# A change to a kernel

A Trainium2 kernel in raw Bass. Each change is traced through the code before it is run; then its result is given, and at the end why.

## The inputs

From the reference program:

~~~python
kernel_name = 'mk_conv_attn_hybrid_d4_conv_nchw256_880e36'
~~~

The reference program's inputs, by name, type and shape:

~~~text
x: float32 [2, 256, 48, 48]
L0_conv_ln_g: float32 [256]
L0_conv_ln_b: float32 [256]
L0_conv_pos_scale: float32 [1]
L0_conv_in_proj_w: float32 [1024, 256]
L0_conv_out_proj_w: float32 [256, 512]
L0_conv_conv_w_f: float32 [512, 4]
L0_conv_conv_b_f: float32 [512]
L0_conv_xproj_w_f: float32 [48, 512]
L0_conv_dtproj_w_f: float32 [512, 16]
L0_conv_dtproj_b_f: float32 [512]
L0_conv_A_log_f: float32 [512, 16]
L0_conv_D_f: float32 [512]
L0_conv_conv_w_b: float32 [512, 4]
L0_conv_conv_b_b: float32 [512]
L0_conv_xproj_w_b: float32 [48, 512]
L0_conv_dtproj_w_b: float32 [512, 16]
L0_conv_dtproj_b_b: float32 [512]
L0_conv_A_log_b: float32 [512, 16]
L0_conv_D_b: float32 [512]
L1_conv_Wqkv: float32 [256, 768]
L1_conv_bqkv: float32 [768]
L1_conv_dw_w: float32 [256, 1, 3, 3]
L1_conv_dw_b: float32 [256]
L1_conv_Wproj: float32 [256, 256]
L1_conv_bproj: float32 [256]
L1_conv_bn1_g: float32 [256]
L1_conv_bn1_b: float32 [256]
L1_conv_bn1_m: float32 [256]
L1_conv_bn1_v: float32 [256]
L1_conv_alpha1: float32 [1]
L1_conv_Wfc1: float32 [256, 2048]
L1_conv_bfc1: float32 [2048]
L1_conv_Wfc2: float32 [2048, 256]
L1_conv_bfc2: float32 [256]
L1_conv_bn2_g: float32 [256]
L1_conv_bn2_b: float32 [256]
L1_conv_bn2_m: float32 [256]
L1_conv_bn2_v: float32 [256]
L1_conv_alpha2: float32 [1]
L2_attn_W_embed: float32 [3, 768, 256]
L2_attn_b_embed: float32 [3, 768]
L2_attn_W_out: float32 [256, 768]
L2_attn_b_out: float32 [256]
L2_ffn_W_gat: float32 [256, 16]
L2_ffn_att_src: float32 [4, 4]
L2_ffn_att_dst: float32 [4, 4]
L2_ffn_b_gat: float32 [16]
L2_ffn_ln_gamma: float32 [16]
L2_ffn_ln_beta: float32 [16]
L2_ffn_W1: float32 [4, 256, 512]
L2_ffn_b1: float32 [4, 512]
L2_ffn_W2: float32 [4, 512, 256]
L2_ffn_b2: float32 [4, 256]
L2_ffn_edge_index: int32 [2, 1048576]
L3_attn_q_weight: float32 [256, 256]
L3_ffn_gate_w: float32 [256, 8]
L3_ffn_gate_b: float32 [8]
L3_ffn_w1: float32 [8, 256, 1024]
L3_ffn_b1: float32 [8, 1024]
L3_ffn_w2: float32 [8, 1024, 256]
L3_ffn_b2: float32 [8, 256]
~~~

## The kernel

This version passes the check below. Parts that the changes do not touch are left out, as marked.

~~~python
import concourse.bass as bass
from concourse import mybir
from contextlib import ExitStack
import numpy as np
F32 = mybir.dt.float32
I32 = mybir.dt.int32
I16 = mybir.dt.int16
BF16 = mybir.dt.bfloat16
ALU = mybir.AluOpType
ACT = mybir.ActivationFunctionType
AX = mybir.AxisListType
P = 128
NB = 2
# ... lines 14 to 16 left out
L = HW * HW
M = NB * L
T = 384
NT = L // T
# ... lines 21 to 31 left out
def sems(nc, ctx, *names):
    return [ctx.enter_context(nc.semaphore(n)) for n in names]
# ... lines 34 to 36 left out
        def _(sp):
            for s in used:
                sp.sem_clear(s)
# ... lines 40 to 57 left out
def norm_image(nc, k, b, eps, N=None):
    DEEP = 3
    TT = T // P
    N = k.N if N is None else N
    with ExitStack() as ctx:
# ... lines 63 to 65 left out
        used = sems(nc, ctx, "x_summed", "mean_ready", "centered", "squared", "sq_summed", "var_ready", "rooted",
                    "inverted", "spread", "normalized")
        x_summed, mean_ready, centered, squared, sq_summed, var_ready, rooted, inverted, spread, normalized = used
# ... lines 69 to 160 left out
def mamba(nc, k, A):
    with ExitStack() as ctx:
        def sb(name, shape, dt=F32):
            return ctx.enter_context(nc.sbuf_tensor(k.name(name), shape, dt))
# ... lines 165 to 184 left out
        used = sems(nc, ctx, "pos_in", "params", "pos_done", "a_exp", "padded", "pad_out")
# ... lines 186 to 217 left out
            def _(dve):
                dve.memset(w.neg1[:], -1.0)
                dve.wait_ge(pos_in, 48)
                for c in range(KC):
                    dve.wait_ge(pos_done, c + 1)
                    for b in range(NB):
                        n = k.X[:, c, b * L:(b + 1) * L]
                        dve.scalar_tensor_tensor(n, n, gb[:, c, 0:1], pos[:, c, :], ALU.mult, ALU.add)
            @block.gpsimd
            def _(pool):
                pool.memset(w.pad[:], 0.0).then_inc(padded, 1)
                pool.wait_ge(params, 160)
                for d in range(2):
                    for j in range(JD):
                        pool.tensor_scalar(w.ddiag[:, d, j, :], k.ident[:], w.vec[:, d, j, 1:2], None, ALU.mult)
            @block.sync
            def _(sp):
                sp.wait_ge(padded, 1)
                for b in range(NB):
                    sp.dma_start(k.xi_dram[b, :, :, L:L + HALO], w.pad[:]).then_inc(pad_out, 16)
                sp.wait_ge(pad_out, 16 * NB)
        fresh(nc, used)
def mamba_chunks(nc, ctx, k, A, w):
    def sb(name, shape, dt=F32):
        return ctx.enter_context(nc.sbuf_tensor(k.name(name), shape, dt))
# ... lines 243 to 252 left out
    V = sb("V", [P, 2, T])
# ... lines 254 to 260 left out
    PS = k.PS
# ... lines 262 to 269 left out
    used = sems(nc, ctx, "da_done", "dbu_done", "h_done", "hc_done", "g_done", "acc_done", "y_taken",
                "dt_ready", "dt_abs", "dt_base", "dt_e", "dt_ln", "dt_v", "dt_v1", "u_done", "u_floor", "w_done", "dt_done",
                "du_done", "xi_ready", "xi_in", "xi_stored", "xi_loaded", "halo_clear", "cd_in", "cv_ready", "xc_done",
                "cv_exp", "sg_ln", "sg_done", "xs_done", "pj_ready", "pj_done", "pj_stored", "z_ready", "z_raw",
                "z_exp", "z_ln", "z_sg", "z_done", "o_ready", "o_added", "xr_in", "yf_stored0", "yf_stored1",
                "yf_in0", "yf_in1", "b_in0", "b_in1", "b_in2", "b_in3", "c_in0", "c_in1", "c_in2", "c_in3")
# ... lines 276 to 856 left out
    used = sems(nc, ctx, "hid_ready", "hid_done", "hid_used", "sum_ready", "sum_used", "sum_added")
# ... lines 858 to 910 left out
        def _(pool):
            pool.sem_inc(sum_added, 1)
            with pool.Fori(0, NT) as c:
                pool.wait_ge(sum_used, c + 1 + 2)
                pool.sem_inc(k.turns, 1)
                last_pool(pool, c).then_inc(sum_added, 1)
        @block.sync
        def _(sp):
            beside.move(sp)
        @block.vector
        def _(dve):
            beside.pack(dve)
    fresh(nc, used)
def linear_attention_block(nc, k, A, b):
    with ExitStack() as ctx:
        def sb(name, shape, dt=F32):
            return ctx.enter_context(nc.sbuf_tensor(k.name(name), shape, dt))
# ... lines 928 to 938 left out
        with ExitStack() as own:
            def sbo(name, shape, dt=F32):
                return own.enter_context(nc.sbuf_tensor(k.name(name), shape, dt))
# ... lines 942 to 1007 left out
                def _(pe):
                    pe.wait_ge(mv_done, 1)
                    pe.matmul(k.PS[:, 0, 0:2 * KC], k.group_w[:], mv[:].rearrange("p i s -> p (i s)"),
                              start=True, stop=True).then_inc(mg_ready, 1)
                @block.scalar
                def _(act):
                    act.wait_ge(l1_loaded, 112)
                    for w in range(2):
                        act.activation(sq[:, :, w], vec[:, :, BN + 4 * w + 3], ACT.Sqrt, bias=k.eps5[:])
                        act.activation(sq[:, :, 2 + w], vec[:, :, BN + 4 * w + 3], ACT.Sqrt, bias=k.eps5[:])
                    act.wait_ge(vg_done, 1)
                    act.activation(g[:, :, 3], g[:, :, 2], ACT.Sqrt, bias=k.eps5[:]).then_inc(root_done, 1)
                @block.gpsimd
                def _(pool):
                    pool.memset(IMG[:], 0.0)
                    pool.wait_ge(l1_loaded, 112)
                    for t in range(TAPS * TAPS):
                        pool.tensor_scalar(dwd[:, t, :], k.ident[:], dw[:, 1, t:t + 1], None, ALU.mult)
# ... lines 1026 to 1180 left out
S = L // 3
ST = S // P
S2 = S // 2
def softmax_attention(nc, k, A, b):
    norm_image(nc, k, b, k.eps5)
    with ExitStack() as ctx:
        def sb(name, shape, dt=F32):
            return ctx.enter_context(nc.sbuf_tensor(k.name(name), shape, dt))
# ... lines 1189 to 1200 left out
        used = sems(nc, ctx, "l2_loaded", "xv_ready", "xv_done")
# ... lines 1202 to 1204 left out
            def _(sp):
                sp.dma_start(w_o[:], A["l2_w_out"]).then_inc(l2_loaded, 16)
                sp.dma_start(b_o[:], A["l2_b_out"]).then_inc(l2_loaded, 16)
                sp.wait_ge(l2_loaded, 32)
            @block.tensor
            def _(pe):
                for t in range(ST):
                    if t >= 2:
                        pe.wait_ge(xv_done, t - 1)
                    for i in range(KC):
                        mm = pe.transpose(k.PS[:, t % 2, i * P:(i + 1) * P], k.N[:, i, 2 * S + t * P:2 * S + (t + 1) * P],
                                          k.ident[:])
                    mm.then_inc(xv_ready, 1)
            @block.vector
            def _(dve):
                for t in range(ST):
                    dve.wait_ge(xv_ready, t + 1)
                    dve.tensor_copy(XV[:, t, :], k.PS[:, t % 2, 0:C]).then_inc(xv_done, 1)
        fresh(nc, used)
        used = sems(nc, ctx, "head_loaded", "e_placed", "ww_ready", "ww_done", "r_ready", "r_done", "s_ready", "max_done",
                    "exp_done", "p_done", "pt_ready", "pt_done", "av_ready", "av_done", "out_ready")
# ... lines 1226 to 1230 left out
                def _(sp):
                    sp.dma_start(w_e[:, :, 0:C], A["l2_w_e"][bass.ds(h, 1)].rearrange("o p i n -> (o p) i n")).then_inc(head_loaded, 16)
                    sp.dma_start(b_e[:], A["l2_b_e"][bass.ds(h, 1)].rearrange("o p i -> (o p) i")).then_inc(head_loaded, 16)
                    sp.wait_ge(head_loaded, 32)
# ... lines 1235 to 1345 left out
TM = M // P
EDGES = 1048576
EC = EDGES // P
EH = EC // 2
SHIFT_BITS = 13
# ... lines 1351 to 1354 left out
HC_ = 16
NU = 2
BW = 1024
BH = BW // NU
NBLK = EC // BW
WIDE = 4
LAST_H = BH - GC * HC_
SPOTS = 2 * (LAST_H // HC_)
# ... lines 1363 to 1381 stand in the diff
            return ctx.enter_context(nc.sbuf_tensor(k.name(name), shape, dt))
        self.k, self.edges, self.h = k, edges, h
        self.V, self.DSTS = sb("V", [P, EH]), sb("dsts", [P, EH])
        self.D, self.D2, self.MV = (sb(n, [P, EH], I16) for n in ("D", "D2", "MV"))
        self.used = sems(nc, ctx, "edges_in", "packed", "edges_out")
        self.edges_in, self.packed, self.edges_out = self.used
    def move(self, sp):
        for dst, w in ((self.V, 0), (self.DSTS, 1)):
            src = self.edges[w].rearrange("(p c) -> p c", p=P)[:, bass.ds(self.h * EH, EH)]
            sp.dma_start(dst[:], src).then_inc(self.edges_in, 16)
        sp.wait_ge(self.packed, 1)
        sp.dma_start(self.k.edges_dram[:, bass.ds(self.h * EH, EH)], self.V[:]).then_inc(self.edges_out, 16)
        sp.wait_ge(self.edges_out, 16)
    def pack(self, dve):
        V, DSTS, D, D2, MV = self.V, self.DSTS, self.D, self.D2, self.MV
        dve.wait_ge(self.edges_in, 32)
        dve.tensor_scalar(MV[:], DSTS[:], float(M), None, ALU.is_ge)
        dve.tensor_scalar(V[:], V[:], float(M - 1), None, ALU.min)
        dve.drain()
        dve.tensor_tensor_scan(D[:], MV[:], MV[:], 0.0, ALU.add, ALU.max)
        dve.tensor_scalar(DSTS[:], DSTS[:], SHIFT_BITS, None, ALU.arith_shift_left)
# ... lines 1403 to 1410 left out
def split_block(nc, k, blk, held, g):
    with ExitStack() as ctx:
        def sb(name, shape, dt=I32):
            return ctx.enter_context(nc.sbuf_tensor(k.name(name), shape, dt))
        VB = sb("VB", [P, BW])
        S_, T_, X_ = (sb(n, [P, BW]) for n in ("S_", "T_", "X_"))
        LIVE, LAST, LOF, HIF, CH_ = (sb(n, [P, BW], F32) for n in ("LIVE", "LAST", "LOF", "HIFb", "CHb"))
        LOB, HIB = (sb(n, [P, BW], BF16) for n in ("LOB", "HIB"))
        D, D2, MV = (sb(n, [P, BW], I16) for n in ("Db", "D2b", "MVb"))
        IDX = sb("IDX", [P, 2, BW])
        DIG = sb("DIG", [P, 2, BW], F32)
        lim = sb("lim", [P, 3], F32)
        used = sems(nc, ctx, "block_in", "last_done", "count_done", "count_row", "lists_done", "lists_out")
        block_in, last_done, count_done, count_row, lists_done, lists_out = used
        def digits(dve, V, lo, hi):
# ... lines 1426 to 1435 left out
        with nc.Block() as block:
            @block.sync
            def _(sp):
                with sp.If(held > 0):
                    for h in range(NU):
                        sp.dma_start(VB[:, h * BH:(h + 1) * BH], k.edges_dram[:, bass.ds(blk * BH + h * EH, BH)])\
                          .then_inc(block_in, 16)
                    sp.wait_ge(last_done, 1)
                    sp.dma_start(k.last_dram[0][:, bass.ds(blk * BW, BW)], LOB[:]).then_inc(lists_out, 16)
# ... lines 1445 to 1451 left out
            def _(dve):
                with dve.If(held > 0):
# ... lines 1454 to 1470 left out
                    dve.drain().then_inc(last_done, 1)
# ... lines 1472 to 1475 left out
                    dve.tensor_scalar(lim[:, NU:NU + 1], D[:, BW - 1:BW], -1.0, float(BW), ALU.mult, ALU.add).then_inc(count_done, 1)
# ... lines 1477 to 1487 left out
                    dve.wait_ge(count_row, 1)
                    dve.tensor_reduce(g.most[:, 0:1], k.PS[0:1, 1, 0:P], AX.X, ALU.max)
                    dve.drain()
                    dve.tensor_copy(g.most_b[:, bass.ds(blk, 1)], g.most[:]).then_inc(lists_done, 1)
            @block.tensor
            def _(pe):
                with pe.If(held > 0):
                    pe.wait_ge(count_done, 1)
                    pe.matmul(k.PS[0:1, 1, 0:P], lim[:, NU:NU + 1], k.ident[:], start=True, stop=True).then_inc(count_row, 1)
        fresh(nc, used)
def split_edges(nc, k, A, g):
    with ExitStack() as own:
        g.left = own.enter_context(nc.sbuf_tensor("left", [P, NU], F32))
        g.iota_b = own.enter_context(nc.sbuf_tensor("iota_b", [P, BW], F32))
        g.ahead = own.enter_context(nc.sbuf_tensor("ahead", [1, NBLK], F32))
        used = sems(nc, own, "cnt_row")
        (cnt_row,) = used
        with nc.Block() as block:
            @block.sync
            def _(sp):
                sp.dma_start(g.iota_b[:], A["c_iota"].broadcast_to([P, BW])).then_inc(g.iota_in, 16)
                for dst, name in ((g.w1, "l2_w1"), (g.w2, "l2_w2"), (g.b1, "l2_b1"), (g.b2, "l2_b2")):
                    sp.dma_start(dst[:], A[name]).then_inc(g.w_loaded, 16)
            @block.tensor
            def _(pe):
                for h in range(NU):
                    mm = pe.matmul(k.PS[0:1, 0, h * P:(h + 1) * P], k.cnt[:, h:h + 1], k.ident[:], start=True, stop=True)
                mm.then_inc(cnt_row, 1)
            @block.vector
            def _(dve):
                dve.tensor_copy(g.left[:], k.cnt[:])
                dve.wait_ge(cnt_row, 1)
                dve.tensor_reduce(g.most[:], k.PS[0:1, 0, 0:NU * P], AX.X, ALU.max)
                dve.wait_ge(g.iota_in, 16)
                dve.drain()
                dve.tensor_copy(g.iota_h[:], g.iota_b[:, 0:P].rearrange("p (n o) -> p n o", o=1).broadcast_to([P, P, HC_]))
                dve.tensor_scalar(g.ahead[:], g.iota_b[0:1, 0:NBLK], -float(BH), g.most[:], ALU.mult, ALU.add)
                dve.drain()
                dve.tensor_scalar(g.ahead[:], g.ahead[:], 0.0, float(BH), ALU.max, ALU.min)
                dve.drain()
# ... lines 1528 to 1535 stand in the diff
    TT = T // P
    NG = NB * NT
    with ExitStack() as ctx:
        def sb(name, shape, dt=F32):
            return ctx.enter_context(nc.sbuf_tensor(k.name(name), shape, dt))
        xs = sb("xs", [P, DEEP, T])
# ... lines 1542 to 1551 stand in the diff
                for s in range(NG + 2):
                    if s < NG:
                        if s >= DEEP:
                            pool.wait_ge(mean_ready, s - DEEP + 1)
                        pool.tensor_tensor(xs[:, s % DEEP, :], k.X[:, 0, s * T:(s + 1) * T], k.X[:, 1, s * T:(s + 1) * T],
# ... lines 1557 to 1563 left out
            def _(pe):
                for s in range(NG + 3):
                    if s < NG:
                        pe.wait_ge(x_summed, s + 1)
                        if s >= DEEP:
                            pe.wait_ge(centered, s - DEEP + 1)
                        pe.matmul(k.PS[:, s % DEEP, :T], k.mean_w[:], xs[:, s % DEEP, :], start=True, stop=True)\
                          .then_inc(mean_ready, 1)
                    if 1 <= s <= NG:
                        v = s - 1
                        pe.wait_ge(sq_summed, v + 1)
                        if v >= DEEP:
                            pe.wait_ge(normalized, v - DEEP + 1)
# ... lines 1577 to 1580 left out
                    if 2 <= s <= NG + 1:
                        v = s - 2
                        pe.wait_ge(inverted, v + 1)
                        for t in range(TT):
                            mm = pe.matmul(k.PS[:, DEEP + v % DEEP, P + t * P:2 * P + t * P],
                                           rstd[:, v % DEEP, t:t + 1].broadcast_to([P, P]), k.ident[:],
                                           start=True, stop=True)
                        mm.then_inc(spread, 1)
                    if s >= 3:
                        v = s - 3
                        b, c = v // NT, v % NT
                        pe.wait_ge(normalized, v + 1)
                        for t in range(TT):
                            at = v * T + t * P
                            for i in range(KC):
                                mm = pe.matmul(k.PS[:, 6 + b, (c * TT + t) * HE:(c * TT + t + 1) * HE],
# ... lines 1597 to 1602 stand in the diff
                    if s < NG:
                        act.wait_ge(centered, s + 1)
                        if s >= DEEP:
                            act.wait_ge(var_ready, s - DEEP + 1)
                        act.activation(sq[:, s % DEEP, :, :], g.NN[:, :, s * T:(s + 1) * T], ACT.Square)\
                           .then_inc(squared, 1)
                    if s >= 1:
                        v = s - 1
                        act.wait_ge(var_ready, v + 1)
                        if v >= DEEP:
                            act.wait_ge(spread, v - DEEP + 1)
                        act.activation(rstd[:, v % DEEP, :], k.PS[:, DEEP + v % DEEP, 0:TT], ACT.Sqrt, bias=k.eps5[:])\
# ... lines 1615 to 1626 stand in the diff
                    h = k.PS[:, 6 + b, 0:LT * HE].rearrange("p (t f) -> p t f", f=HE)
                    for w in range(2):
                        att = g.att[:, w, :].rearrange("p (o f) -> p o f", o=1).broadcast_to([P, LT, HE])
                        if b:
                            dve.wait_ge(h_scaled, 2 * b)
# ... lines 1632 to 1634 left out
                    for w in range(2):
                        dst = (g.GS if w == 0 else g.GD)[:, at, 0:E2]
                        dve.tensor_reduce(dst, tmp[:, w, :, :].rearrange("p t (h e) -> p t h e", e=E2), AX.X, ALU.add)\
                           .then_inc(h_scaled, 1)
                    dve.drain().then_inc(gs_done, 1)
                for s in range(NG + 2):
                    if s < NG:
                        dve.wait_ge(mean_ready, s + 1)
                        mean = k.PS[:, s % DEEP, :T].rearrange("p (o t) -> p o t", o=1).broadcast_to([P, KC, T])
                        dve.tensor_tensor(g.NN[:, :, s * T:(s + 1) * T], k.X[:, :, s * T:(s + 1) * T], mean, ALU.subtract)\
                           .then_inc(centered, 1)
                    if 1 <= s <= NG:
                        v = s - 1
                        dve.wait_ge(rooted, v + 1)
                        dve.reciprocal(rstd[:, v % DEEP, :], rstd[:, v % DEEP, :]).then_inc(inverted, 1)
                    if s >= 2:
                        v = s - 2
                        dve.wait_ge(spread, v + 1)
                        root = k.PS[:, DEEP + v % DEEP, P:P + T].rearrange("p (o t) -> p o t", o=1)\
# ... lines 1654 to 1662 stand in the diff
        g = Core()
        def keep(name, shape, dt=F32):
            return top.enter_context(nc.sbuf_tensor(k.name(name), shape, dt))
        g.most = keep("most", [1, 1])
        g.most_b = keep("most_b", [1, NBLK], I32)
        g.held_b = keep("held_b", [1, NBLK], I32)
        g.iota_h = keep("iota_h", [P, P, HC_], BF16)
        g.NN = keep("NN", [P, KC, M])
        g.w1 = keep("w1g", [P, KC, E2 * F2])
        g.w2 = keep("w2g", [P, NM, C])
# ... lines 1673 to 1679 stand in the diff
            g.GS = sbo("GS", [P, TM, ROW])
            g.GD = sbo("GD", [P, TM, 2 * E2])
            g.w_gat = sbo("w_gat", [P, KC, HE])
# ... lines 1683 to 1687 left out
            with nc.Block() as block:
                @block.sync
                def _(sp):
                    sp.dma_start(g.w_gat[:], A["l2_w_gat"]).then_inc(used[0], 16)
                    sp.dma_start(g.att[:], A["l2_att"].broadcast_to([P, 2, HE])).then_inc(used[0], 16)
                    sp.dma_start(g.rows[:], A["l2_g_rows"].broadcast_to([P, 3, HE])).then_inc(used[0], 16)
# ... lines 1694 to 1700 stand in the diff
        gated_experts(nc, k, A, g)
def graph_tables(nc, k, g):
    with ExitStack() as ctx:
        def sb(name, shape, dt=F32):
            return ctx.enter_context(nc.sbuf_tensor(k.name(name), shape, dt))
        pm = sb("pm", [P, 2, E2])
        U = sb("U", [P, TM, E2])
        used = sems(nc, ctx, "part_max", "all_max", "table_done", "self_done", "tables_out")
# ... lines 1709 to 1711 left out
        with nc.Block() as block:
            @block.vector
            def _(dve):
                dve.tensor_reduce(pm[:, 0, :], g.GS[:, :, 0:E2].rearrange("p t h -> p h t"), AX.X, ALU.max)\
# ... lines 1716 to 1728 left out
                dve.tensor_tensor(g.SELF[:], g.SELF[:], U[:], ALU.subtract).then_inc(table_done, 1)
            @block.gpsimd
            def _(pool):
                pool.wait_ge(part_max, 1)
                pool.partition_all_reduce(pm[:, 1, :], pm[:, 0, :], P, bass.bass_isa.ReduceOp.max).then_inc(all_max, 1)
            @block.scalar
            def _(act):
                act.wait_ge(table_done, 1)
                act.activation(g.SELF[:], g.SELF[:], ACT.Exp).then_inc(self_done, 1)
            @block.sync
            def _(sp):
                sp.wait_ge(table_done, 1)
                sp.dma_start(k.dst_dram.rearrange("(t p) f -> p t f", p=P), g.GD[:]).then_inc(tables_out, 16)
                sp.wait_ge(tables_out, 16)
                sp.wait_ge(g.s_out, 16 * NB)
        fresh(nc, used)
def edge_sums(nc, k, g):
# ... lines 1746 to 1748 left out
            def _(pe):
                pe.matmul(k.PS[:, 0, 0:TM], k.zeros[:, 0:P], k.zeros[:, 0:TM], start=start, stop=not start)
                for n in range(2):
                    pe.matmul(k.PS[:, 4 + n, 0:HI * ROW], k.zeros[:, 0:P], k.zeros[:, 0:HI * ROW], start=start, stop=not start)
    zeroes(True)
    with nc.Fori(0, NBLK) as blk:
        longest = nc.values_load(g.most_b[0:1, bass.ds(blk, 1)], min_val=0, max_val=BW)
        held = nc.values_load(g.held_b[0:1, bass.ds(blk, 1)], min_val=0, max_val=BH)
# ... lines 1757 to 1759 left out
def block_sums(nc, k, g, blk, longest, held):
    with ExitStack() as ctx:
        def sb(name, shape, dt=F32):
            return ctx.enter_context(nc.sbuf_tensor(k.name(name), shape, dt))
# ... lines 1764 to 1772 left out
        LOB, HIB = (sb(n, [P, BW], BF16) for n in ("LOB", "HIB"))
        OLB = sb("OLB", [P, NU, P, HC_], BF16)
        OHB = sb("OHB", [P, NU, TM, HC_], BF16)
        used = sems(nc, ctx, "ix_in0", "ix_in1", "dg_in0", "dg_in1", "last_in", "e_sum", "e_exp", "rows_used",
                    "r_done", "added", "hot_done", "hot_used")
# ... lines 1778 to 1784 left out
        with nc.Block() as block:
# ... lines 1786 to 1827 left out
            def _(dve):
                def spot(n, at, b):
                    dve.wait_ge(hot_used, n + 1)
                    dve.sem_inc(k.turns, 1)
                    lo = LOB[:, at].rearrange("p (o c) -> p o c", o=1).broadcast_to([P, P, HC_])
                    hi = HIB[:, at].rearrange("p (o c) -> p o c", o=1).broadcast_to([P, TM, HC_])
# ... lines 1834 to 1940 left out
            def _(sp):
                for s in used:
                    sp.sem_clear(s)
            @block.gpsimd
            def _(pool):
                for s in k.rs_in + k.rd_in:
                    pool.dma_reset(range(s.num, s.num + 1))
                    pool.sem_clear(s)
def gates(nc, k, g):
    with ExitStack() as ctx:
        def sb(name, shape, dt=F32):
            return ctx.enter_context(nc.sbuf_tensor(k.name(name), shape, dt))
# ... lines 1953 to 1962 left out
        used = sems(nc, ctx, "lr_in", "lw_sum", "lw_exp", "g_var", "g_root", "g_diff", "g_exp", "ge_done", "gt_ready", "gt_done", "gates_out")
# ... lines 1964 to 1968 left out
        with nc.Block() as block:
            @block.vector
            def _(dve):
# ... lines 1972 to 2045 left out
                dve.tensor_tensor(diff, diff, first, ALU.subtract).then_inc(g_diff, 1)
# ... lines 2047 to 2059 left out
            def _(act):
                act.wait_ge(lw_sum, 1)
                act.activation(LW[:], LW[:], ACT.Exp).then_inc(lw_exp, 1)
                act.wait_ge(g_var, 1)
                act.activation(st[:, 1, :], st[:, 1, :], ACT.Sqrt, bias=k.eps5[:]).then_inc(g_root, 1)
                act.wait_ge(g_diff, 1)
                act.activation(st[:, 2, :], st[:, 2, :], ACT.Exp).then_inc(g_exp, 1)
            @block.tensor
            def _(pe):
                pe.wait_ge(ge_done, 1)
                for n in range(2):
                    mm = pe.transpose(k.PS[0:2 * TM, n, 0:P], GE[:, 2 * n:2 * n + 2, :].rearrange("p e t -> p (e t)"),
                                      k.ident[:])
                mm.then_inc(gt_ready, 1)
            @block.sync
            def _(sp):
                sp.dma_start(LR[:], k.src_dram[M - 1:M, :].broadcast_to([P, ROW])).then_inc(lr_in, 16)
                sp.wait_ge(lr_in, 16)
                sp.wait_ge(gt_done, 1)
                for n in range(2):
                    sp.dma_start(k.gate_dram[n * 2 * TM:(n + 1) * 2 * TM, :], GR[:, n, :]).then_inc(gates_out, 16)
                sp.wait_ge(gates_out, 32)
        fresh(nc, used)
def gated_experts(nc, k, A, g):
    with ExitStack() as ctx:
        def sb(name, shape, dt=F32):
            return ctx.enter_context(nc.sbuf_tensor(k.name(name), shape, dt))
        w1, w2, b1, b2 = g.w1, g.w2, g.b1, g.b2
# ... lines 2088 to 2093 stand in the diff
        gate_in, g4_in = (gate_in0, gate_in1), (g4_in0, g4_in1)
        FREE = NM - 1
        with nc.Block() as block:
            @block.sync
            def _(sp):
                rows = k.gate_dram.rearrange("(e t) p -> e (t p)", e=E2)
                flat = rows.rearrange("(o e) n -> o e n", o=1)
                with sp.Fori(0, NT) as i:
                    for u in range(2):
                        sp.wait_ge(sum_used, i * 2 + u + 1)
                        sp.sem_inc(k.turns, 1)
# ... lines 2105 to 2110 stand in the diff
                pe.wait_ge(g.w_loaded, 64)
                with pe.Fori(0, NT) as i:
                    for u in range(2):
                        c = i * 2 + u
# ... lines 2115 to 2174 left out
        used = sems(nc, own, "t_ready", "t_done")
# ... lines 2176 to 2178 left out
            def _(pe):
                for t in range(LT):
                    if t >= 4:
                        pe.wait_ge(t_done, t - 3)
                    for i in range(KC):
                        mm = pe.transpose(k.PS[:, t % 4, i * P:(i + 1) * P], k.N[:, i, t * P:(t + 1) * P], k.ident[:])
                    mm.then_inc(t_ready, 1)
            @block.vector
            def _(dve):
                for t in range(LT):
                    dve.wait_ge(t_ready, t + 1)
                    dve.tensor_copy(dst[:, t, :], k.PS[:, t % 4, 0:C]).then_inc(t_done, 1)
        fresh(nc, used)
def sigmoid_attention(nc, k, A, b):
    with ExitStack() as ctx:
        def sb(name, shape, dt=F32):
            return ctx.enter_context(nc.sbuf_tensor(k.name(name), shape, dt))
# ... lines 2196 to 2201 left out
        used = sems(nc, ctx, "sc_ready", "att_done", "att_used", "val_ready", "val_used")
# ... lines 2203 to 2249 left out
            def _(dve):
                dve.sem_inc(val_used, 2)
                with dve.Fori(0, NT // 2) as i:
                    for u in range(2):
                        c = i * 2 + u
                        dve.wait_ge(val_ready, c + 2)
                        dve.sem_inc(k.turns, 1)
                        x = k.X[:, :, bass.ds(b * L + c * T, T)]
                        dve.tensor_tensor(x, x, k.PS[:, 4 + 2 * u:4 + 2 * u + KC, :T], ALU.add).then_inc(val_used, 1)
        fresh(nc, used)
def sigmoid_input(nc, k, A, b, w_q, QT, XT):
    DEEP = 3
    TT = T // P
    with ExitStack() as ctx:
        def sb(name, shape, dt=F32):
            return ctx.enter_context(nc.sbuf_tensor(k.name(name), shape, dt))
# ... lines 2266 to 2268 left out
        used = sems(nc, ctx, "w_in", "x_summed", "mean_ready", "centered", "squared", "sq_summed", "var_ready", "rooted",
                    "inverted", "spread", "normalized", "t_ready", "t_done", "q_ready", "q_done")
        (w_in, x_summed, mean_ready, centered, squared, sq_summed, var_ready, rooted,
         inverted, spread, normalized, t_ready, t_done, q_ready, q_done) = used
        with nc.Block() as block:
            @block.sync
            def _(sp):
                sp.dma_start(w_q[:], A["l3_w_q"]).then_inc(w_in, 16)
# ... lines 2277 to 2290 left out
            def _(pe):
                for s in range(NT + 3):
# ... lines 2293 to 2319 left out
                    if 2 <= s <= NT + 1:
# ... lines 2321 to 2326 left out
                        mm.then_inc(spread, 1)
# ... lines 2328 to 2336 left out
            def _(act):
                for s in range(NT + 3):
                    if s < NT:
                        act.wait_ge(centered, s + 1)
# ... lines 2341 to 2344 left out
                    if 1 <= s <= NT:
                        v = s - 1
                        act.wait_ge(var_ready, v + 1)
                        if v >= DEEP:
                            act.wait_ge(spread, v - DEEP + 1)
# ... lines 2350 to 2357 left out
            def _(dve):
                for s in range(NT + 3):
                    if s < NT:
                        dve.wait_ge(mean_ready, s + 1)
                        mean = k.PS[:, s % 2, :T].rearrange("p (o t) -> p o t", o=1).broadcast_to([P, KC, T])
                        dve.tensor_tensor(k.N[:, :, s * T:(s + 1) * T], k.X[:, :, bass.ds(b * L + s * T, T)],
                                          mean, ALU.subtract).then_inc(centered, 1)
                    if 1 <= s <= NT:
                        v = s - 1
                        dve.wait_ge(rooted, v + 1)
                        dve.reciprocal(rstd[:, v % DEEP, :], rstd[:, v % DEEP, :]).then_inc(inverted, 1)
                    if 2 <= s <= NT + 1:
                        v = s - 2
                        dve.wait_ge(spread, v + 1)
                        root = k.PS[:, 2 + v % 2, P:P + T].rearrange("p (o t) -> p o t", o=1).broadcast_to([P, KC, T])
                        n = k.N[:, :, v * T:(v + 1) * T]
                        dve.tensor_tensor(n, n, root, ALU.mult).then_inc(normalized, 1)
# ... lines 2375 to 2379 left out
NE = 8
F = 4 * C
FBE = F // P
CAP = (5 * M // 4 + NE - 1) // NE
RT = 120
NR = CAP // RT
CH = CAP // 2
END = float(NE * CAP + 1)
# ... lines 2388 to 2404 stand in the diff
        def sb(name, shape, dt=F32):
            return ctx.enter_context(nc.sbuf_tensor(k.name(name), shape, dt))
        XT = sb("XT5", [P, LT, C])
        transposed_image(nc, k, XT)
# ... lines 2409 to 2412 left out
        SI = sb("SI", [P, LT], I32)
        used = sems(nc, ctx, "lg_ready", "lg_shifted", "lg_exp", "oh_done", "count_ready", "slot_done")
# ... lines 2415 to 2417 left out
        with nc.Block() as block:
            @block.tensor
            def _(pe):
                for t in range(LT):
                    for i in range(KC):
                        mm = pe.matmul(k.PS[:, 0, t * NE:(t + 1) * NE], k.N[:, i, t * P:(t + 1) * P], st.gate_w[:, i, :],
# ... lines 2424 to 2430 left out
            def _(act):
                act.wait_ge(lg_shifted, 1)
                act.activation(LG[:], LG[:], ACT.Exp).then_inc(lg_exp, 1)
            @block.vector
            def _(dve):
# ... lines 2436 to 2443 left out
                dve.tensor_tensor(LG[:], LG[:], wide(mx), ALU.subtract).then_inc(lg_shifted, 1)
# ... lines 2445 to 2460 left out
                dve.tensor_tensor(OH[:], POS[:], wide(base), ALU.is_equal).then_inc(oh_done, 1)
# ... lines 2462 to 2500 left out
def capacity_mixture(nc, k, A):
    with ExitStack() as top:
        st = Core()
        def keep(name, shape, dt=F32):
            return top.enter_context(nc.sbuf_tensor(k.name(name), shape, dt))
# ... lines 2506 to 2513 left out
        used = sems(nc, top, "gate_in")
        with nc.Block() as block:
            @block.vector
            def _(dve):
                dve.memset(st.PF[:, 0, :], 0.0)
                dve.memset(st.ones[:], 1.0)
            @block.sync
            def _(sp):
                sp.dma_start(st.gate_w[:], A["l3_gate_w"]).then_inc(used[0], 16)
                sp.dma_start(st.tri[:], A["c_tri"]).then_inc(used[0], 16)
                sp.dma_start(st.gate_b[:], A["l3_gate_b"].broadcast_to([P, NE])).then_inc(used[0], 16)
                sp.dma_start(st.key[:], A["c_key"].broadcast_to([P, NE])).then_inc(used[0], 16)
                sp.wait_ge(used[0], 64)
                sp.wait_ge(k.buf_clear, 16 * ZN)
# ... lines 2528 to 2533 left out
def experts(nc, ctx, k, A):
    def sb(name, shape, dt=F32):
        return ctx.enter_context(nc.sbuf_tensor(k.name(name), shape, dt))
# ... lines 2537 to 2544 left out
    used = sems(nc, ctx, "e_loaded0", "e_loaded1", "rows_in0", "rows_in1", "x_ready", "x_done", "h5_ready", "h5_done",
                "y_ready", "y_done", "y_sent0", "y_sent1", "e_done")
# ... lines 2547 to 2648 left out
GT = 4
NG = TM // GT
def combine(nc, k, st):
    with ExitStack() as ctx:
        def sb(name, shape, dt=F32):
            return ctx.enter_context(nc.sbuf_tensor(k.name(name), shape, dt))
# ... lines 2655 to 2659 left out
        used = sems(nc, ctx, "y_weighed", "y_clean", "yt_ready", "yt_added")
# ... lines 2661 to 2670 left out
            def _(pool):
                for n in range(NG):
                    for t in range(n * GT, (n + 1) * GT):
                        pool.indirect_dma_start(
                            out=YG[:, t, :], out_offset=None, in_=k.y_dram,
                            in_offset=bass.IndirectOffsetOnAxis(ap=st.GI[:, t:t + 1], axis=0),
                            bounds_check=NE * CAP - 1, oob_is_err=False).then_inc(k.row_in[n], 16)
# ... lines 2678 to 2719 left out
def build(nc, A, out, start=0, upto=99):
    with ExitStack() as ctx:
# ... lines 2722 to 2727 left out
        k.X = ctx.enter_context(nc.sbuf_tensor("X", [P, KC, M], F32))
        k.ident = ctx.enter_context(nc.sbuf_tensor("ident", [P, P], F32))
# ... lines 2730 to 2734 left out
        k.PS = ctx.enter_context(nc.psum_tensor("PS", [P, 8, BANK], F32))
# ... lines 2736 to 2738 left out
        k.edges_dram = nc.dram_tensor("edges_dram", [P, EC], I32, kind="Internal").ap()
        k.idx_dram = nc.dram_tensor("idx_dram", [2, P, EC], I32, kind="Internal").ap()
        k.dig_dram = nc.dram_tensor("dig_dram", [2, P, EC], F32, kind="Internal").ap()
        k.last_dram = nc.dram_tensor("last_dram", [2, P, EC], BF16, kind="Internal").ap()
# ... lines 2743 to 2745 left out
        k.buf_dram = nc.dram_tensor("buf_dram", [NE * CAP, C], F32, kind="Internal").ap()
        k.y_dram = nc.dram_tensor("y_dram", [NE * CAP, C], F32, kind="Internal").ap()
        k.row_sent = ctx.enter_context(nc.semaphore("row_sent"))
        k.row_in = [ctx.enter_context(nc.semaphore(f"row_in{n}")) for n in range(NG)]
        k.zeroed = ctx.enter_context(nc.semaphore("zeroed"))
        k.buf_clear = ctx.enter_context(nc.semaphore("buf_clear"))
# ... lines 2752 to 2754 left out
        with nc.Block() as block:
            @block.vector
            def _(dve):
                dve.memset(k.zeros[:], 0.0)
                dve.memset(k.eps5[:], 1e-5)
# ... lines 2760 to 2762 left out
        k.N = ctx.enter_context(nc.sbuf_tensor("N", [P, KC, L], F32))
        if start <= 1 <= upto:
            with nc.Fori(0, NB) as b:
                linear_attention_block(nc, k, A, b)
        if start <= 2 <= upto:
            with nc.Fori(0, NB) as b:
# ... lines 2769 to 2776 stand in the diff
        if start <= 5 <= upto:
            capacity_mixture(nc, k, A)
        with ExitStack() as own:
            (stored,) = sems(nc, own, "stored")
            with nc.Block() as block:
                @block.sync
                def _(sp):
                    for b in range(NB):
                        sp.dma_start(out[b].rearrange("(k p) n -> p k n", p=P), k.X[:, :, b * L:(b + 1) * L])\
                          .then_inc(stored, 16)
                    sp.wait_ge(stored, 16 * NB)
def layout(inputs):
    a = {n: np.asarray(v) for n, v in inputs.items()}
    A = {"x": a["x"].reshape(NB, C, L)}
# ... lines 2791 to 2855 left out
    A = {n: nc.dram_tensor(f"in_{n}", v.shape, mybir.dt.from_np(v.dtype), kind="ExternalInput").ap()
         for n, v in arrays.items()}
# ... lines 2858 to 2861 left out
~~~

## The check

Each version is built for the chip and then run in the instruction-level simulator with its race detector on. The run must end, and the outputs must be finite and agree with the reference within bounds. A version can fail by a data race, a semaphore race, a deadlock, NaN or inf, wrong values, a read of memory that it has not written, or a refusal by the build. The simulator fills memory that was never written with NaN and refuses most reads of bytes that still belong to an earlier tile.

## Change 1, to the kernel above

~~~diff
--- before.py
+++ after.py
@@ -1363,19 +1363,20 @@
 HI = TM // 2
 SLOPE = 0.2
 def front(dve, V, D, D2, MV, width):
-    cur, nxt = D, D2
+    for s in range(width.bit_length() - 1):
+        front_round(dve, V, D, D2, MV, width, s)
+def front_round(dve, V, D, D2, MV, width, s):
     bits = width.bit_length() - 1
-    for s in range(bits):
-        w = width - (1 << s)
-        dve.tensor_scalar(MV[:], cur[:], 1 << s, None, ALU.bitwise_and)
+    cur, nxt = (D2, D) if s % 2 else (D, D2)
+    w = width - (1 << s)
+    dve.tensor_scalar(MV[:], cur[:], 1 << s, None, ALU.bitwise_and)
+    dve.drain()
+    if s < bits - 1:
+        dve.scalar_tensor_tensor(nxt[:], MV[:], 0.0, cur[:], ALU.is_equal, ALU.mult)
         dve.drain()
-        if s < bits - 1:
-            dve.scalar_tensor_tensor(nxt[:], MV[:], 0.0, cur[:], ALU.is_equal, ALU.mult)
-            dve.drain()
-            dve.copy_predicated(nxt[:, 0:w], MV[:, 1 << s:width], cur[:, 1 << s:width])
-        dve.copy_predicated(V[:, 0:w], MV[:, 1 << s:width], V[:, 1 << s:width])
-        dve.drain()
-        cur, nxt = nxt, cur
+        dve.copy_predicated(nxt[:, 0:w], MV[:, 1 << s:width], cur[:, 1 << s:width])
+    dve.copy_predicated(V[:, 0:w], MV[:, 1 << s:width], V[:, 1 << s:width])
+    dve.drain()
 class EdgeLists:
     def __init__(self, nc, ctx, k, edges, h):
         def sb(name, shape, dt=I32):
@@ -1528,8 +1529,9 @@
                 dve.tensor_copy(g.most_b[:], g.ahead[:])
                 dve.tensor_copy(g.held_b[:], g.ahead[:])
         fresh(nc, used)
-        with nc.Fori(0, NBLK) as blk:
-            held = nc.values_load(g.most_b[0:1, bass.ds(blk, 1)], min_val=0, max_val=BH)
+        graph_features(nc, k, A, g)
+        with nc.Fori(1, NBLK) as blk:
+            held = nc.values_load(g.held_b[0:1, bass.ds(blk, 1)], min_val=0, max_val=BH)
             split_block(nc, k, blk, held, g)
 def graph_features(nc, k, A, g):
     DEEP = 3
@@ -1542,10 +1544,21 @@
         sq = sb("sq", [P, DEEP, KC, T])
         rstd = sb("rstd", [P, DEEP, TT])
         tmp = sb("tmp_h", [P, 2, LT, HE])
+        VB = sb("VB0", [P, BW], I32)
+        S_, T_, X_ = (sb(n, [P, BW], I32) for n in ("S0", "T0", "X0"))
+        LIVE, LAST, HIF = (sb(n, [P, BW]) for n in ("LIVE0", "LAST0", "HIF0"))
+        CH_, LOF = (k.N[:, 0, n * BW:(n + 1) * BW] for n in range(2))
+        LOB, HIB = (sb(n, [P, BW], BF16) for n in ("LOB0", "HIB0"))
+        D, D2, MV = (sb(n, [P, BW], I16) for n in ("D0", "D20", "MV0"))
+        IDX = sb("IDX0", [P, 2, BW], I32)
+        DIG = k.N[:, 1, 0:2 * BW].rearrange("p (w n) -> p w n", w=2)
+        lim = sb("lim0", [P, NU + 1])
         used = sems(nc, ctx, "x_summed", "mean_ready", "centered", "squared", "sq_summed", "var_ready", "rooted",
-                    "inverted", "spread", "normalized", "h_ready", "h_scaled", "gs_done")
+                    "inverted", "spread", "normalized", "h_ready", "h_scaled", "gs_done", "block_in", "last_done",
+                    "count_done", "count_row", "lists_done", "lists_out")
         (x_summed, mean_ready, centered, squared, sq_summed, var_ready, rooted,
-         inverted, spread, normalized, h_ready, h_scaled, gs_done) = used
+         inverted, spread, normalized, h_ready, h_scaled, gs_done, block_in, last_done,
+         count_done, count_row, lists_done, lists_out) = used
         with nc.Block() as block:
             @block.gpsimd
             def _(pool):
@@ -1597,6 +1610,9 @@
                                                g.NN[:, i, at:at + P], g.w_gat[:, i, :], start=(i == 0), stop=(i == KC - 1))
                         if c == NT - 1:
                             mm.then_inc(h_ready, 1)
+                pe.wait_ge(centered, NG)
+                pe.wait_ge(count_done, 1)
+                pe.matmul(k.PS[0:1, 0, 0:P], lim[:, NU:NU + 1], k.ident[:], start=True, stop=True).then_inc(count_row, 1)
             @block.scalar
             def _(act):
                 for s in range(NG + 1):
@@ -1615,12 +1631,77 @@
                            .then_inc(rooted, 1)
             @block.sync
             def _(sp):
+                for h in range(NU):
+                    sp.dma_start(VB[:, h * BH:(h + 1) * BH], k.edges_dram[:, h * EH:h * EH + BH]).then_inc(block_in, 16)
+                sp.wait_ge(last_done, 1)
+                sp.dma_start(k.last_dram[0][:, 0:BW], LOB[:]).then_inc(lists_out, 16)
+                sp.dma_start(k.last_dram[1][:, 0:BW], HIB[:]).then_inc(lists_out, 16)
                 for b in range(NB):
+                    if b == 1:
+                        sp.wait_ge(lists_done, 1)
+                        for w in range(2):
+                            sp.dma_start(k.idx_dram[w][:, 0:BW], IDX[:, w, :]).then_inc(lists_out, 16)
+                            sp.dma_start(k.dig_dram[w][:, 0:BW], DIG[:, w, :]).then_inc(lists_out, 16)
                     sp.wait_ge(gs_done, b + 1)
                     sp.dma_start(k.src_dram[b * L:(b + 1) * L, :].rearrange("(t p) f -> p t f", p=P),
                                  g.GS[:, b * LT:(b + 1) * LT, :]).then_inc(g.s_out, 16)
+                sp.wait_ge(lists_out, 96)
             @block.vector
             def _(dve):
+                def digits(lo, hi):
+                    dve.tensor_scalar(T_[:], VB[:], SHIFT_BITS, None, ALU.arith_shift_right)
+                    dve.drain()
+                    dve.tensor_scalar(X_[:], T_[:], P - 1, None, ALU.bitwise_and)
+                    dve.drain()
+                    dve.tensor_copy(lo, X_[:])
+                    dve.drain()
+                    dve.tensor_scalar(X_[:], T_[:], 7, None, ALU.arith_shift_right)
+                    dve.drain()
+                    dve.tensor_copy(hi, X_[:])
+                    dve.drain()
+                def split(n):
+                    if n == 0:
+                        dve.wait_ge(block_in, 16 * NU)
+                        dve.tensor_copy(lim[:, 0:NU], g.left[:])
+                        dve.tensor_scalar(S_[:], VB[:], (1 << SHIFT_BITS) - 1, None, ALU.bitwise_and)
+                        dve.drain()
+                        for h in range(NU):
+                            dve.tensor_scalar(LIVE[:, h * BH:(h + 1) * BH], g.iota_b[:, 0:BH], lim[:, h:h + 1], None,
+                                              ALU.is_lt)
+                        dve.tensor_scalar(g.left[:], g.left[:], -float(BH), None, ALU.add)
+                        dve.tensor_copy(CH_, S_[:])
+                        dve.drain()
+                        dve.scalar_tensor_tensor(LAST[:], CH_, float(M - 1), LIVE[:], ALU.is_equal, ALU.mult)
+                        dve.drain()
+                        dve.tensor_tensor(LIVE[:], LIVE[:], LAST[:], ALU.subtract)
+                        dve.drain()
+                    elif n == 1:
+                        dve.tensor_scalar(MV[:], LIVE[:], -1.0, 1.0, ALU.mult, ALU.add)
+                        dve.drain()
+                        dve.tensor_tensor_scan(D[:], MV[:], MV[:], 0.0, ALU.add, ALU.max)
+                        dve.drain()
+                        dve.tensor_scalar(lim[:, NU:NU + 1], D[:, BW - 1:BW], -1.0, float(BW), ALU.mult, ALU.add)\
+                           .then_inc(count_done, 1)
+                        dve.scalar_tensor_tensor(D2[:], MV[:], 0.0, D[:], ALU.is_equal, ALU.mult)
+                        dve.drain()
+                    elif n == 2:
+                        digits(LOF, HIF[:])
+                        dve.scalar_tensor_tensor(HIF[:], HIF[:], 1.0, LAST[:], ALU.add, ALU.mult)
+                        dve.tensor_copy(LOB[:], LOF)
+                        dve.drain()
+                        dve.tensor_scalar(HIB[:], HIF[:], -1.0, None, ALU.add)
+                        dve.drain().then_inc(last_done, 1)
+                    elif n < 13:
+                        front_round(dve, VB, D2, D, MV, BW, n - 3)
+                    else:
+                        dve.tensor_scalar(IDX[:, 0, :], VB[:], (1 << SHIFT_BITS) - 1, None, ALU.bitwise_and)
+                        dve.tensor_scalar(IDX[:, 1, :], VB[:], SHIFT_BITS, None, ALU.arith_shift_right)
+                        dve.tensor_scalar(LIVE[:], g.iota_b[:], lim[:, NU:NU + 1], None, ALU.is_lt)
+                        digits(DIG[:, 0, :], HIF[:])
+                        dve.tensor_scalar(IDX[:, 1, :], IDX[:, 1, :], float(M - 1), None, ALU.min)
+                        dve.scalar_tensor_tensor(HIF[:], HIF[:], 1.0, LIVE[:], ALU.add, ALU.mult)
+                        dve.drain()
+                        dve.tensor_scalar(DIG[:, 1, :], HIF[:], -1.0, None, ALU.add).then_inc(lists_done, 1)
                 def heads(b):
                     at = slice(b * LT, (b + 1) * LT)
                     dve.wait_ge(h_ready, b + 1)
@@ -1654,9 +1735,14 @@
                                 .broadcast_to([P, KC, T])
                         n = g.NN[:, :, v * T:(v + 1) * T]
                         dve.tensor_tensor(n, n, root, ALU.mult).then_inc(normalized, 1)
+                    split(s)
                     if s == NT + 4:
                         heads(0)
                 heads(1)
+                dve.wait_ge(count_row, 1)
+                dve.tensor_reduce(g.most[:, 0:1], k.PS[0:1, 0, 0:P], AX.X, ALU.max)
+                dve.drain()
+                dve.tensor_copy(g.most_b[:, 0:1], g.most[:])
         fresh(nc, used)
 def graph_mixture(nc, k, A):
     with ExitStack() as top:
@@ -1673,7 +1759,6 @@
         g.b1 = keep("b1g", [P, NM])
         g.b2 = keep("b2g", [E2, C])
         g.iota_in, g.w_loaded, g.s_out = sems(nc, top, "iota_in", "w_loaded", "s_out")
-        split_edges(nc, k, A, g)
         with ExitStack() as own:
             def sbo(name, shape, dt=F32):
                 return own.enter_context(nc.sbuf_tensor(k.name(name), shape, dt))
@@ -1694,7 +1779,7 @@
                     sp.dma_start(g.iota[:], A["c_iota"][:, 0:P].broadcast_to([P, P])).then_inc(used[0], 16)
                     sp.wait_ge(used[0], 64)
             fresh(nc, used)
-            graph_features(nc, k, A, g)
+            split_edges(nc, k, A, g)
             graph_tables(nc, k, g)
             edge_sums(nc, k, g)
             gates(nc, k, g)
@@ -2088,6 +2173,7 @@
         GB = sb("GB", [P, 2, E2, T])
         G4 = sb("G4", [E2, 2, T])
         H = sb("Hg", [P, NM, T])
+        zero = sb("zero", [P, ZW])
         used = sems(nc, ctx, "gate_in0", "gate_in1", "g4_in0", "g4_in1", "hid_ready", "hid_done", "hid_gated",
                     "hid_used", "sum_ready", "sum_used")
         gate_in0, gate_in1, g4_in0, g4_in1, hid_ready, hid_done, hid_gated, hid_used, sum_ready, sum_used = used
@@ -2105,6 +2191,14 @@
                         at = bass.ds((i * 2 + u) * T, T)
                         sp.dma_start(GB[:, u, :, :], flat[:, :, at].broadcast_to([P, E2, T])).then_inc(gate_in[u], 16)
                         sp.dma_start(G4[:, u, :], rows[:, at]).then_inc(g4_in[u], 16)
+                sp.wait_ge(k.zeroed, 1)
+                for n in range(ZN):
+                    sp.dma_start(k.buf_dram.rearrange("(i p r) c -> i p (r c)", i=ZN, p=P)[n], zero[:])\
+                      .then_inc(k.buf_clear, 16)
+                sp.wait_ge(k.buf_clear, 16 * ZN)
+            @block.gpsimd
+            def _(pool):
+                pool.memset(zero[:], 0.0).then_inc(k.zeroed, 1)
             @block.tensor
             def _(pe):
                 pe.sem_inc(sum_ready, 1)
@@ -2388,17 +2482,6 @@
 NO_SLOT = 8192.0
 ZN = 9
 ZW = NE * CAP * C // (P * ZN)
-def clear_buffer(nc, k, zero):
-    with nc.Block() as block:
-        @block.vector
-        def _(dve):
-            dve.memset(zero[:], 0.0).then_inc(k.zeroed, 1)
-        @block.sync
-        def _(sp):
-            sp.wait_ge(k.zeroed, 1)
-            for i in range(ZN):
-                sp.dma_start(k.buf_dram.rearrange("(i p r) c -> i p (r c)", i=ZN, p=P)[i], zero[:])\
-                  .then_inc(k.buf_clear, 16)
 def route_image(nc, k, A, b, st):
     norm_image(nc, k, b, k.eps5)
     with ExitStack() as ctx:
@@ -2769,8 +2852,6 @@
                 softmax_attention(nc, k, A, b)
         if start <= 3 <= upto:
             graph_mixture(nc, k, A)
-        zero = ctx.enter_context(nc.sbuf_tensor("zero", [P, ZW], F32))
-        clear_buffer(nc, k, zero)
         if start <= 4 <= upto:
             with nc.Fori(0, NB) as b:
                 sigmoid_attention(nc, k, A, b)
~~~

### Trace

1. Hunks in order.
- `front` becomes a loop over the new `front_round(dve, V, D, D2, MV, width, s)`; it touches V, D, D2 and MV.
- `split_edges` calls `graph_features` after its own block; its loop becomes `Fori(1, NBLK)` and `held` comes from `g.held_b`.
- `graph_features` gains VB0, S0, T0, X0, LIVE0, LAST0, HIF0, LOB0, HIB0, D0, D20, MV0, IDX0, lim0, three views of `k.N`, and six semaphores.
- Tensor queue: a final matmul into PS bank 0. Sync queue: loads and stores for block 0. Vector queue: `split(s)` per trip and a tail that writes `g.most_b[:, 0:1]`.
- `graph_mixture`: `split_edges` replaces the `graph_features` call, inside `own`.
- `gated_experts`: tile `zero`, a Pool memset, nine DMAs to `buf_dram`. `clear_buffer` and its call go.

2. `front_round` parity. The old loop began with `cur, nxt = D, D2` and swapped each round. The new `(D2, D) if s % 2 else (D, D2)` gives s=0 cur=D, s=1 cur=D2, s=9 cur=D2: the same alternation. With width 1024, `bits` is 10, `w` is 1023 at s=0, 992 at s=5, 512 at s=9. `if s < bits - 1` still skips the `nxt` write only at s=9. Each round ends in `dve.drain()`, so splitting the loop across trips loses no fence. Equivalent.

3. Trip count. `TM` is 36 if HW is 48, which agrees with CAP = 720, NR = 6 and ZN = 9; so L = 2304, M = 4608, NT = 6, NG = 12. The vector loop `range(NG + 2)` runs s = 0..13. `split(0)`, `split(1)`, `split(2)` are setup; n = 3..12 give rounds 0..9; n = 13 reaches `else`. All ten rounds and the final stage happen exactly once. A loop one trip short would have dropped the lists; 14 trips is exact.

4. Does `front_round(dve, VB, D2, D, MV, BW, n - 3)` start on valid data? Trip 1 writes MV, drains, scans into D, drains, then `scalar_tensor_tensor(D2[:], ...)` and drains. Round 0 has cur=D2, written, and nxt=D, fully overwritten before the predicated copy. The `lim` column takes D[:, 1023] at trip 1, before D becomes scratch at trip 3. The drain after the D2 write also retires that `lim` read. No unwritten read.

5. Other vector fences. The Trainium skill (VectorE page) warns that its automatic pipeline flush does not make a same-engine read-after-write safe. Trip 0: `lim` and S_ are written, drained, then read; LIVE's two halves and CH_ are drained before LAST; LAST is drained before LIVE is reduced. Updating `g.left` follows the drained copy that read it. Trip 2: `digits` ends in a drain; HIF and LOB are drained before HIB; `last_done` rides the last drain. Trip 13: the first IDX[:, 1] write precedes the drains in `digits`, so the `min` is ordered; that `min` and HIF are drained before the DIG[:, 1] write carrying `lists_done`. DIG[:, 0] and IDX are therefore retired when sync sees 1. Closed.

6. Is `k.N` free? CH_ occupies [:, 0, 0:1024], LOF [:, 0, 1024:2048], DIG [:, 1, 0:2048]; row length is 2304, so all fit. The printed lines of `graph_features` read `k.X` and write `g.NN`, not `k.N`. LOF and CH_ do not overlap DIG. Every view is written over its full width before it is read. The DIG stores finish before the block ends through `sp.wait_ge(lists_out, 96)`.

7. DMA counts. `block_in` takes two increments of 16, and the wait is `16 * NU` = 32. `lists_out` takes two stores after `last_done` and four at b == 1: 6 x 16 = 96. Only full totals are waited on, as the DMA page requires for shared semaphores. The source `h * EH:h * EH + BH` equals the generic formula at blk=0. LOB, HIB, IDX and DIG are not rewritten while their stores run. LAST and HIF are never stored.

8. Cycle of waits? Sync waits `last_done` (trip 2), then `gs_done` 1 (heads(0), trip 10), then `lists_done` (trip 13), then `gs_done` 2. The vector queue needs from sync only `block_in`, issued first. Trip 0 increments `centered` before `split(0)`, so the pipeline is only delayed. The tail's `count_row` wait follows heads(1); the tensor queue reaches its matmul after its last projection, which needs `normalized` 12, given at trip 13. `count_done` came at trip 1. No cycle.

9. Bank 0 collision? Mean matmuls rotate over banks 0..2 and the vector engine reads them until the twelfth `centered`. `pe.wait_ge(centered, NG)` orders the new write after every such read. Variance and spread use banks 3..5, heads 6 and 7. Vector reads bank 0 again only after `count_row`. The matmul has start and stop set, with `lim` [P,1] and `k.ident` as SBUF operands: legal, one [1,128] output row. Closed by that wait.

10. Block 0 bookkeeping. `split_edges` fills both `most_b` and `held_b` from `ahead`; the new `held` load from `held_b` has the same initial value. Loop blocks start at 1 with `g.left` already reduced by BH in trip 0, matching the `LIVE` test against one block's remaining counts. The tail overwrites `g.most` only after `ahead` was computed in the earlier block. Block 0 runs even if held is 0; then LIVE is 0 everywhere and the count is 0, which is harmless. Lines 1454 to 1470, the generic form, are left out, so exact agreement rests on the printed parts: limit formula, `lists_done`, `last_done`.

11. Order in `graph_mixture`. `w_gat`, `att` and `rows` are awaited by `sp.wait_ge(used[0], 64)` before `split_edges` runs. `g.left` and `g.iota_b` are allocated and written in its block before `graph_features`, and remain open in `own`. `g.s_out` is still awaited in `graph_tables`, later than its producers.

12. Space. Features add 47,104 bytes plus `lim`, beside xs 4,608 and sq 9,216, tmp and `iota_b` 4,096. `split_block` alone already holds about 63,500 plus `iota_b`, so the new features stage is near an existing peak; GS, GD and a few small tiles now sit under both. F2 and several constants are left out, so no total forms. This remains an open risk.

13. Buffer clearing. Pool memsets `zero` and raises `k.zeroed`; sync waits 1 and issues nine DMAs, then waits 144 before the tile is released. ZW = 8*720*256/1152 = 1280, matching five rows of 256. `capacity_mixture` still waits for the same 144. The gate loop before it depends on `sum_used`, not on the clear. Pool writes SBUF only, which is legal. Whether a hidden line of this block already gives Pool a body is left out.

14. Weighing. No printed line gives a race, hang or wrong value. The riskiest new access is the count matmul into bank 0, closed by `pe.wait_ge(centered, NG)`; next is DIG in `k.N`, closed by `lists_done` and `lists_out` 96. The remaining doubt is SBUF space, where a refusal by the build would come first. The forecast is a pass.

Verdict before the run: it passes the check (chance of passing: 80 in 100).

### Result

The version passed the check. It also gave the right result on a Trainium2 chip.

## Why change 1 passed

A near version failed with a data race:

~~~text
PsumBankConflict: PSUM bank conflict (core 0): DVE READ(PS) and the earlier PE WRITE(PS) both use PSUM bank 7, partitions 0-31, and nothing orders them: the earlier instruction is PE instruction #4799 and engine DVE is only synchronized with PE instructions through #4787.
Prior Instruction I-29587 :  PE Matmult out=[dt.float32@PS_set+3856:[[4096, 128], [1, 16]]] in=[dt.float32@w_gat_95_set+16:[[32, 128], [1, 16]], dt.float32@NN_88_set+9088:[[9216, 128], [1, 128]]] start_tensor_calc=False stop_tensor_calc=True tile_size=(128, 128) tile_position=(0, 0)  update:S[h_ready]++1
[cut]
~~~

From that version to this one:

~~~diff
--- before.py
+++ after.py
@@ -1611,8 +1611,7 @@
                         if c == NT - 1:
                             mm.then_inc(h_ready, 1)
-                    if s == 5:
-                        pe.wait_ge(count_done, 1)
-                        pe.matmul(k.PS[0:1, 7, 3 * P:4 * P], lim[:, NU:NU + 1], k.ident[:], start=True, stop=True)\
-                          .then_inc(count_row, 1)
+                pe.wait_ge(centered, NG)
+                pe.wait_ge(count_done, 1)
+                pe.matmul(k.PS[0:1, 0, 0:P], lim[:, NU:NU + 1], k.ident[:], start=True, stop=True).then_inc(count_row, 1)
             @block.scalar
             def _(act):
@@ -1703,9 +1702,5 @@
                         dve.scalar_tensor_tensor(HIF[:], HIF[:], 1.0, LIVE[:], ALU.add, ALU.mult)
                         dve.drain()
-                        dve.tensor_scalar(DIG[:, 1, :], HIF[:], -1.0, None, ALU.add)
-                        dve.wait_ge(count_row, 1)
-                        dve.tensor_reduce(g.most[:, 0:1], k.PS[0:1, 7, 3 * P:4 * P], AX.X, ALU.max)
-                        dve.drain()
-                        dve.tensor_copy(g.most_b[:, 0:1], g.most[:]).then_inc(lists_done, 1)
+                        dve.tensor_scalar(DIG[:, 1, :], HIF[:], -1.0, None, ALU.add).then_inc(lists_done, 1)
                 def heads(b):
                     at = slice(b * LT, (b + 1) * LT)
@@ -1745,4 +1740,8 @@
                         heads(0)
                 heads(1)
+                dve.wait_ge(count_row, 1)
+                dve.tensor_reduce(g.most[:, 0:1], k.PS[0:1, 0, 0:P], AX.X, ALU.max)
+                dve.drain()
+                dve.tensor_copy(g.most_b[:, 0:1], g.most[:])
         fresh(nc, used)
 def graph_mixture(nc, k, A):
~~~

The easiest place to break is the PSUM bank used for the count. The near version put it in bank 7 at `k.PS[0:1, 7, 3 * P:4 * P]`, which is also the bank of the second image's head products (`6 + b`).

There the vector engine's trip 13 gives `normalized` its twelfth increment, which releases the tensor engine's last head matmuls. The same trip then ran `tensor_reduce` on bank 7 behind `count_row`, an increment made back at tensor trip 5. Nothing ordered that read with the last head writes. The message names the earlier write: offset 3856 is 272 words into bank 7, the eighteenth block of 16 columns, and it updates `h_ready`. The reading instruction is not named; it is likely that `tensor_reduce`, since `heads(1)` waits for `h_ready` 2. Different columns do not help: the Trainium skill's PSUM page makes the conflict one of bank and quadrant, and the message says the same.

In the passing version the matmul comes after all head matmuls and targets bank 0. `pe.wait_ge(centered, NG)` puts it after all twelve of the vector engine's mean reads, four of which are in bank 0. The reduce moves behind `heads(1)` and `dve.wait_ge(count_row, 1)`, so no other tensor write to bank 0 is open when it reads.

The trace in hindsight. The forecast was right. Step 9 decided it: bank 0, and the read only after `count_row`. The recounted trips, banks, 96, 144, 47,104 bytes and ZW = 1280 hold. The row length 9216 in the near version's message confirms M = 4608, which step 3 took as a condition. The build and run settle step 12's space doubt. Step 10's equality with the generic form and step 13's Pool body rested on left-out lines; the passing result bears both out for this run.

To carry over. When a small matmul is slipped into a running pipeline, list every engine that touches its PSUM bank and quadrant until the result is read, and check that a wait orders each one; disjoint columns of the bank are not enough.
